# A change to a kernel

A Trainium2 kernel in raw Bass. Each change is traced through the code before it is run; then its result is given, and at the end why.

## The inputs

From the reference program:

~~~python
kernel_name = 'mk_conv_preact_d2_conv_nhwc192_r2_d35baf'
~~~

The reference program's inputs, by name, type and shape:

~~~text
x: float32 [2, 128, 128, 96]
L0_conv_w_qkv: float32 [1, 1, 96, 288]
L0_conv_b_qkv: float32 [288]
L0_conv_w_dw: float32 [3, 3, 1, 288]
L0_conv_b_dw: float32 [288]
L0_conv_temperature: float32 [1, 4, 1, 1]
L0_conv_w_out: float32 [1, 1, 96, 96]
L0_conv_b_out: float32 [96]
~~~

## The kernel

This version passes the check below. Parts that the changes do not touch are left out, as marked.

~~~python
from contextlib import ExitStack
import concourse.bass as bass
from concourse import mybir
ALU = mybir.AluOpType
ACT = mybir.ActivationFunctionType
X = mybir.AxisListType.X
F32 = mybir.dt.float32
F16 = mybir.dt.float16
BF16 = mybir.dt.bfloat16
I32 = mybir.dt.int32
U32 = mybir.dt.uint32
P = 128
B, H, W, C = 2, 128, 128, 96
# ... lines 14 to 16 left out
GN = 32
GC = C // GN
TAPS = [(dy, dx) for dy in range(3) for dx in range(3)]
WSCALE = 1024.0
# ... lines 21 to 23 left out
KK = 9
MR = MC * KK
HM, WM = W - 2, C - 2
# ... lines 27 to 34 left out
CW = 5 * CK
# ... lines 36 to 40 left out
SLAB = 16
# ... lines 42 to 55 left out
        last = nc.vector.bn_stats(stats[:, g, bass.ds(q, 1), :].rearrange("p a s -> p (a s)"),
                                  img[:, bass.ds(row, QROWS), GC * g:GC * g + GC])
    return last
def group_stats_local(nc, c, stats, part, dev):
    parts = stats[:, :, 0:NQ, :].rearrange("p g q (e s) -> p g (q e) s", s=3)
    m, v = parts[:, :, :, 1], parts[:, :, :, 2]
    c.then_wait(nc.vector.tensor_reduce(part[:, 0, :], m, X, ALU.add))
    nc.vector.tensor_reduce(part[:, 1, :], v, X, ALU.add)
    c.then_wait(nc.vector.tensor_scalar(part[:, 0, :], part[:, 0, :], 0.5 / NQ, None, ALU.mult))
    c.then_wait(nc.vector.tensor_tensor(dev[:], m, part[:, 0, :].unsqueeze(2).to_broadcast([P, GN, 2 * NQ]),
                                        ALU.subtract))
    c.then_wait(nc.vector.tensor_tensor(dev[:], dev[:], dev[:], ALU.mult))
    c.then_wait(nc.vector.tensor_reduce(part[:, 2, :], dev[:], X, ALU.add))
    c.then_wait(nc.vector.scalar_tensor_tensor(part[:, 1, :], part[:, 2, :], float(QROWS * GC // 2),
                                               part[:, 1, :], ALU.mult, ALU.add))
    c.then_wait(nc.vector.tensor_scalar(part[:, 1, :], part[:, 1, :], 1.0 / (H * GC), None, ALU.mult))
def group_stats(nc, dve, c, stats, dev, part, ps, mom, ready, summed, rooted):
    group_stats_local(nc, c, stats, part, dev)
    c.then_wait(nc.vector.tensor_copy(part[:, 3, :], part[:, 0, :]))
# ... lines 75 to 77 left out
    c.then_wait(nc.vector.tensor_tensor(part[:, 0, :], part[:, 0, :], mom[:, 0, :], ALU.subtract))
    c.then_wait(nc.vector.tensor_tensor(part[:, 0, :], part[:, 0, :], part[:, 0, :], ALU.mult))
    c.then_wait(nc.vector.tensor_tensor(part[:, 1, :], part[:, 1, :], part[:, 0, :], ALU.add))
# ... lines 81 to 83 left out
def group_stats_sums(nc, pe, k, part, ps, ready, summed):
    for step, line in ((0, 3), (1, 1)):
        pe.wait_ge(ready, step + 1)
        nc.tensor.matmul(ps[:, step, :], k["mean_ones"][:, :], part[:, line, :], start=True,
# ... lines 88 to 91 left out
def channel_moments(nc, dve, c, k, part, mom, mom_c, ps, ps_col, sems):
    group_stats(nc, dve, c, k["stats"], k["dev"], part, ps, mom, sems["stat_ready"], sems["stat_summed"],
                sems["stat_rooted"])
    c.then_wait(nc.vector.tensor_copy(mom_c[0:1].rearrange("p m (g j) -> p m g j", j=GC),
                                      mom[0:1].unsqueeze(3).to_broadcast([1, 2, GN, GC])))
    dve.sem_inc(sems["mom_row"], 1)
    dve.wait_ge(sems["mom_col"], 1)
    nc.vector.tensor_scalar(k["mom_t"][:, 0:1], ps_col[0:C, 0:1], -1.0, None, ALU.mult)
    c.then_wait(nc.vector.tensor_copy(k["mom_t"][:, 1:2], ps_col[0:C, 1:2]))
    dve.sem_inc(sems["mom_col"], 1)
def channel_moments_sums(nc, pe, k, part, mom_c, ps, ps_col, sems):
    group_stats_sums(nc, pe, k, part, ps, sems["stat_ready"], sems["stat_summed"])
    pe.wait_ge(sems["mom_row"], 1)
    for j in range(2):
        last = nc.tensor.matmul(ps_col[0:C, j:j + 1], mom_c[0:1, j, :], k["ident"][0:1, 0:1], start=True, stop=True)
    last.then_inc(sems["mom_col"], 1)
# ... lines 108 to 111 left out
def stack_rest(eng, hi, lo, wc, sem):
    by_dx = lambda t, lines, dx: t[lines].rearrange("p (a b) o -> p a b o", b=3)[:, :, dx, :]
    for dx in range(3):
        for dst, src in ((wc[32 * dx:32 * dx + 32], by_dx(hi, slice(64, C), dx)),
                         (wc[C + dx:C + dx + 1], by_dx(hi, slice(C, CV), dx)),
                         (wc[C + 3 + dx:C + 4 + dx], by_dx(lo, slice(C, CV), dx))):
            eng.dma_start(dst, src).then_inc(sem, 16)
def prepare(nc, k, ins, x, img, att_sems):
    BLOCK = 4 * C
    with ExitStack() as ctx:
        sb = lambda n, s, d: ctx.enter_context(nc.sbuf_tensor(n, s, d))
# ... lines 123 to 126 left out
        dw = sb("dw", [KK + 1, 3 * C], F32)
        dw_qk = sb("dw_qk", [KK + 1, 2 * C], F32)
# ... lines 129 to 133 left out
        half_dw = sb("half_dw", [C, 3, KK + 1], F32)
# ... lines 135 to 142 left out
        part = sb("p_part", [P, 4, GN], F32)
        mom = sb("p_mom", [P, 2, GN], F32)
        mom_c = sb("p_mom_c", [1, 2, C], F32)
# ... lines 146 to 149 left out
        zeroed, made, rounded, turned, dve_own, split, stacked, stacked_c, lined, moved, diag_a, folded = (
# ... lines 151 to 155 left out
        dw_t = ps_t[0:C, 3 * CV:3 * CV + 3 * (KK + 1)].rearrange("p (b t) -> p b t", b=3)
# ... lines 157 to 180 left out
        def _(pool):
            nc.gpsimd.memset(k["ident"][:, :], 0.0).then_inc(zeroed, 1)
            pool.wait_ge(zeroed, 1)
            nc.gpsimd.affine_select(k["ident"][:, :], k["ident"][:, :], [[-1, P]], ALU.not_equal, 1.0,
# ... lines 185 to 194 left out
            tap = lambda u: half_dw[:, :, u:KK:3]
# ... lines 196 to 202 left out
            nc.gpsimd.tensor_tensor(diag_w[:, 1], k["ident"][0:C, 0:C].unsqueeze(1).to_broadcast([C, 12, C]),
# ... lines 204 to 207 left out
            for i, op in ((1, ALU.add), (2, ALU.subtract)):
                at = 3 * i + 1
                nc.gpsimd.tensor_tensor(v_bias[:, at:at + 1], v_bias[:, at:at + 1], half_dw[:, 2, KK:KK + 1], op
# ... lines 211 to 221 left out
            for j in range(6):
                h, g = divmod(j, 3)
                at = (slice(None), slice(4 * g, 4 * g + 4), slice(C * h, C * h + C))
                pool.wait_ge(rounded, j + 1)
# ... lines 226 to 229 left out
            nc.gpsimd.memset(k["zeros"][:, :], 0.0)
# ... lines 231 to 239 left out
            nc.gpsimd.affine_select(k["same_block"][:, :], k["same_block"][:, :], [[-MC, KK], [0, MC]],
# ... lines 241 to 248 left out
            nc.gpsimd.affine_select(k["same_block"][:, :], k["same_block"][:, :], [[MC, KK], [0, MC]],
                                    ALU.is_ge, 0.0, base=MC - 1, channel_multiplier=-1)
        @block.vector
        def _(dve):
# ... lines 253 to 257 left out
            channel_moments(nc, dve, c, k, part, mom, mom_c, sums, ps_col, att_sems)
        @block.scalar
        def _(act):
            act.dma_start(w_aug[0:C, :], ins["w_qkv"].rearrange("a b c o -> (a b c) o")).then_inc(weights_in, 16)
            act.dma_start(w_aug[C:CV, :], ins["b_qkv"].rearrange("(a o) -> a o", a=1)).then_inc(weights_in, 16)
            act.dma_start(dw[0:KK, :], ins["w_dw"].rearrange("a b c o -> (a b c) o")).then_inc(weights_in, 16)
            act.dma_start(dw[KK:KK + 1, :], ins["b_dw"].rearrange("(a o) -> a o", a=1)).then_inc(weights_in, 16)
# ... lines 265 to 268 left out
            for i in range(2):
                nc.scalar.activation(of_half(b_mid[:, i, :]), by_half(b_row[:, 0:2 * C]), ACT.Copy,
                                     scale=(0.5 - i) * WSCALE)
            act.wait_ge(turned, 1)
            nc.scalar.activation(half_dw[:], dw_t, ACT.Copy, scale=0.5 * WSCALE)
            nc.scalar.activation(k["w_v"][:, :], ps_t[0:C, 2 * CV:3 * CV], ACT.Copy)
            for i, u in ((0, 0), (3, 2)):
                nc.scalar.activation(taps[:, :, 3 * i:3 * i + 3], dw_t[:, 0:2, u:KK:3], ACT.Copy, scale=WSCALE)
                nc.scalar.activation(k["taps_v"][:, 3 * i:3 * i + 3], dw_t[:, 2, u:KK:3], ACT.Copy, scale=WSCALE)
# ... lines 278 to 280 left out
            for t in range(12):
                last = nc.scalar.activation(diag_w[:, 0, t, :], k["ident"][0:C, 0:C], ACT.Identity,
                                            scale=taps[:, 0, t:t + 1])
                if t % 4 == 3:
                    last.then_inc(diag_a, 1)
            for j in range(6):
# ... lines 287 to 291 left out
                nc.scalar.activation(w_32[at], product, ACT.Copy).then_inc(rounded, 1)
            act.wait_ge(split, 6)
            stack_rest(act, wqk_hi, wqk_lo, k["wc"], stacked_c)
            group_stats_root(nc, act, k, sums, mom, att_sems["stat_summed"], att_sems["stat_rooted"])
        @block.tensor
        def _(pe):
            pe.wait_ge(zeroed, IDENT)
            pe.wait_ge(made, 1)
            rows = lambda n: k["ident"][0:n, 0:n]
# ... lines 301 to 303 left out
            for h in range(3):
                of = dw[:, 2 * C:3 * C] if h == 2 else dw_qk[:, C * h:C * h + C]
                last = nc.tensor.transpose(dw_t[:, h, :], of, rows(KK + 1))
            last.then_inc(turned, 1)
            pe.wait_ge(made, 2)
            for j in range(6):
# ... lines 310 to 314 left out
                last = nc.tensor.matmul(ps_w[j][0:CV, 0:BLOCK], w_t[:, h, :],
                                        diag_w[:, h, 4 * g:4 * g + 4, :].rearrange("p t o -> p (t o)"), start=True,
                                        stop=(g != 1), skip_group_check=True)
                if g == 1:
                    for i in range(2):
                        last = nc.tensor.matmul(ps_w[j][0:CV, 3 * C * i:3 * C * i + C], last_c[:, :],
                                                b_mid[:, i, C * h:C * h + C], start=False, stop=True,
                                                skip_group_check=True)
                last.then_inc(folded, 1)
            channel_moments_sums(nc, pe, k, part, mom_c, sums, ps_col, att_sems)
ATT_SEMS = ("stat_ready", "stat_summed", "stat_rooted", "a_dve", "padded", "ones_in", "turned", "normed", "v0_made",
            "v_made", "hi_done", "lo_done", "mom_row", "mom_col", "conv_done", "s_made", "t_made", "d_made", "y_made",
# ... lines 327 to 330 left out
def attention(nc, b, k, x, img, v_dram, x1_rows, x1_out, sems):
# ... lines 332 to 342 left out
    with ExitStack() as ctx:
        sb = lambda n, s, d: ctx.enter_context(nc.sbuf_tensor(f"{n}{b}", s, d))
# ... lines 345 to 351 left out
        part = sb("part", [P, GN], F32)
# ... lines 353 to 374 left out
        (stat_ready, stat_summed, stat_rooted, dve_own, padded, ones_in, turned, normed, v0_made, v_made, hi_done,
         lo_done, mom_row, mom_col, conv_done, s_made, t_made, d_made, y_made, qk_hi, qk_lo, gram_done, gram_out, att,
# ... lines 377 to 391 left out
        taps_of = lambda bank: bank[:, 0:3 * C].rearrange("p (t o) -> p t o", o=C)
        tail_of = lambda bank: bank[:, 3 * C:4 * C]
# ... lines 394 to 397 left out
        def _(sp):
# ... lines 399 to 405 left out
            def spread(u):
# ... lines 407 to 411 left out
                for dx in range(3):
                    sp.dma_start(flat(xc, u)[32 * dx:32 * dx + 32, 0:SLOT - dx], lo(2, dx)).then_inc(done, 16)
# ... lines 414 to 453 left out
        def _(pool):
# ... lines 455 to 460 left out
            def v_terms(u, which):
# ... lines 462 to 470 left out
                for i, (p_, q_, op) in enumerate(V_TERMS):
# ... lines 472 to 497 left out
        def _(dve):
            c = Count(dve, dve_own)
            dve.wait_ge(padded, 1)
            def first_terms():
                dve.wait_ge(normed, 2)
                out = vt[:, 0].rearrange("p (j i) x -> p i j x", i=4)
                for i, (p_, q_, op) in enumerate(V_TERMS):
# ... lines 505 to 531 left out
            def constants(u):
                plane_i, plane_f = k["plane_i"], k["plane_f"]
                if u == 2:
                    nc.vector.tensor_scalar(k["minus_ident"][:, :], k["ident"][:, :], -1.0, None, ALU.mult)
                elif u == 3:
                    nc.vector.tensor_copy(k["ident16"][:, :], k["ident"][:, :])
                elif u == 4:
                    nc.vector.tensor_copy(k["iota"][:, :], k["iota_i"][:, :])
                    nc.vector.tensor_copy(k["group_base"][:, :], plane_i[:, :])
                    nc.vector.tensor_reduce(k["own"][:, :], k["ident"][0:MR, 0:MR].rearrange("p (j d) -> p d j", d=MC),
# ... lines 542 to 547 left out
                elif u == 6:
                    nc.vector.tensor_scalar(k["group_base"][:, :], k["group_base"][:, :], plane_f[:, :], float(PLANE),
                                            ALU.subtract, ALU.mult)
                    for half_ in range(2):
                        last = nc.vector.tensor_scalar(k["own_block"][:, half_, :], k["iota"][:, 0:KK], -float(half_),
                                                       plane_f[:, :], ALU.add, ALU.is_equal)
                    c.then_wait(last)
                elif u == 7:
                    for s in range(KK):
# ... lines 557 to 559 left out
                elif u == 8:
                    nc.vector.tensor_scalar(k["first_part"][:, :], k["second_block"][:, :], -1.0, 1.0 / MC, ALU.mult,
                                            ALU.add)
                    nc.vector.tensor_scalar(k["iota_less"][:, :], k["iota"][:, 0:KK], -float(MC), None, ALU.add)
# ... lines 564 to 589 left out
            c.then_wait(nc.vector.tensor_tensor(diag[:], g_sum[:], k["ident"][0:C, 0:C].unsqueeze(1)
# ... lines 591 to 616 left out
            for r, i in enumerate(LINES):
# ... lines 618 to 661 left out
            def pivot_sum():
                c.then_wait(nc.vector.tensor_tensor(part[:, :], stat(0)[:, :, 0, 1], stat(0)[:, :, 1, 1], ALU.add))
# ... lines 664 to 667 left out
            def share(n, first, steps, j):
                i = n - first
                if 0 <= i < steps:
                    groups = range(GN * i // steps, GN * (i + 1) // steps)
# ... lines 672 to 674 left out
                    if i == steps - 1:
# ... lines 676 to 702 left out
        def _(act):
            def high(u):
# ... lines 705 to 711 left out
                nc.scalar.activation(xa[0:C, u % SLOTS, :, 1:W + 1], vt[:, u % 2], ACT.Identity, scale=mom_t[:, 1:2]
# ... lines 713 to 740 left out
            def lay_out(t):
                i, d = divmod(t, 3)
                by = k["taps_v"][:, t:t + 1]
                for to, of in ((k["wv_u"][:, t, 0:C], slice(0, C)), (k["wv_u"][:, t, C:WV], slice(0, WV - C)),
                               (k["wv_c"][:, i, 32 * d:32 * d + 32], slice(64, C))):
                    nc.scalar.activation(to, k["w_v"][:, of], ACT.Identity, scale=by)
# ... lines 747 to 781 left out
            for r, i in enumerate(LINES):
# ... lines 783 to 787 left out
            for n in range(UNITS):
# ... lines 789 to 791 left out
                nc.scalar.activation(side[:, n % 2, :, 0:C2], ps[n % 2][:, 1, 0:2 * C2].rearrange("p (j r) -> p j r", j=2), ACT.Copy, scale=1.0 / WSCALE
                                     ).then_inc(o_s, 1)
        @block.tensor
        def _(pe):
# ... lines 796 to 799 left out
            def turn(u):
# ... lines 801 to 805 left out
                for r in range(3 if u == UNITS - 1 else 4):
                    last = nc.tensor.transpose(ps_w[0:C, u % 2, r * W:r * W + W], img[:, 4 * u + 1 + r, :],
                                               k["ident"][:, :])
                last.then_inc(turned, 1)
            def conv(out, u, slot, j, lines, wa, wb, wc, ready=None):
                for i in lines:
# ... lines 812 to 815 left out
                    for dx in range(3):
                        mm(xa[:, slot, 4 * j + i, dx:dx + W], wa[:, 3 * i + dx, :], dx == 0, False)
                        mm(xb[:, slot, 4 * j + i, dx:dx + W], wb[:, 3 * i + dx, :], False, False)
# ... lines 819 to 824 left out
            def add_zeros(bank, n):
                for _ in range(n):
                    nc.tensor.matmul(bank[:, 0:2 * C2], k["zeros"][:, 0:P], k["zeros"][:, 0:2 * C2], start=True, stop=True)
            def conv_qk(n):
                bank = ps[n % 2]
                out = lambda i: bank[:, PLACE[i][0], C2 * PLACE[i][1]:C2 * PLACE[i][1] + C2]
# ... lines 831 to 834 left out
            def grams(n):
                pe.wait_ge(qk_lo, n + 1)
                for r in range(2):
                    for h in range(2):
                        v = qk[:, n % 4, r, :].rearrange("p (a o) -> p a o", a=2)[:, :, C * h:C * h + C]
                        last = nc.tensor.matmul(ps_g[0:C, C2 * h:C2 * h + C2], qk[:, n % 4, r, C * h:C * h + C], v,
                                                start=False, stop=False, skip_group_check=True)
                last.then_inc(gram_done, 1)
            rows_in(0)
            nc.tensor.transpose(ps_w[0:C, 1, 0:W], img[:, 0, :], k["ident"][:, :]).then_inc(turned, 1)
            turn(0)
            nc.tensor.matmul(ps_g[0:C, 0:2 * C2], k["zeros"][:, 0:C], k["zeros"][:, 0:2 * C2], start=True,
                             stop=False, skip_group_check=True)
# ... lines 848 to 850 left out
            for _ in range(12):
                nc.tensor.matmul(ps_g[0:C, 0:2 * C2], k["zeros"][:, 0:C], k["zeros"][:, 0:2 * C2], start=False,
                                 stop=False, skip_group_check=True)
# ... lines 854 to 865 left out
            nc.tensor.matmul(ps_g[0:C, 0:2 * C2], k["zeros"][:, 0:C], k["zeros"][:, 0:2 * C2], start=False,
                             stop=True, skip_group_check=True).then_inc(gram_done, 1)
# ... lines 868 to 870 left out
            for h in range(2):
                last = nc.tensor.transpose(ps[0][0:C, 0, C * h:C * h + C], gram[:, h, C:C2], k["ident"][0:C, 0:C])
# ... lines 873 to 875 left out
            for h in range(2):
                last = nc.tensor.transpose(ps[1][0:C, 0, C * h:C * h + C], g_sum[:, h, :], k["ident"][0:C, 0:C])
# ... lines 878 to 885 left out
            for i in LINES:
                for dx in range(3):
                    for bank, first in ((wide[i], 0), (rest[i], 32)):
                        nc.tensor.matmul(bank[:, C * dx:C * dx + C], k["wv_u"][:, 3 * i + dx, first:first + P], mix[:, :],
# ... lines 890 to 907 left out
            for n in range(1, UNITS):
# ... lines 909 to 917 left out
                if n == 17:
                    pe.wait_ge(pivot_in, 1)
                    nc.tensor.matmul(ps_s[:, 0, :], k["mean_ones"][:, :], part[:, :], start=True, stop=True
# ... lines 921 to 924 left out
def motif_grams(nc, b, k, img, x_after, f_dram, x1_rows, x1_out, att_sems, sems):
# ... lines 926 to 938 left out
    with ExitStack() as ctx:
        sb = lambda n, s, d: ctx.enter_context(nc.sbuf_tensor(f"{n}{b}", s, d))
# ... lines 941 to 950 left out
        part = sb("m_part", [P, 4, GN], F32)
# ... lines 952 to 960 left out
        sel = g_half[0:MG, 2, 0:6 * KK].rearrange("p (v j) -> p v j", j=KK)
        block_picks = sb("block_picks", [MG, 3, KK], F32)
        both = sb("both", [P, 2, 3, KK], F32)
        bank = [ctx.enter_context(nc.psum_tensor(f"ps_m{j}_{b}", [P, 512], F32)) for j in range(8)]
        acc, ps_hi, ps_lo = bank[0:4], bank[4:6], bank[6:8]
        ps_s, ps_t, ps_a = bank[7], bank[4:7], bank[0:2]
# ... lines 967 to 986 left out
        def _(sp):
            if b + 1 < B:
                for s_ in att_sems.values():
# ... lines 990 to 1023 left out
        def _(act):
            act.wait_ge(ready, 2)
            nc.scalar.activation(mom[:, 1, :], part[:, 1, :], ACT.Sqrt, bias=k["eps"][:, 0:1]).then_inc(rooted, 1)
# ... lines 1027 to 1035 left out
            def out(u):
                act.wait_ge(turn_hi, u + 1)
                for q, col in places(u):
                    if q >= 2:
                        act.wait_ge(chunk_done, q - 1)
                    last = nc.scalar.activation(columns(turned_hi[q % 2], col), six(ps_hi[u % 2]), ACT.Copy)
                last.then_inc(out_hi, 1)
# ... lines 1043 to 1049 left out
            for j in (0, 2):
                act.wait_ge(chunk_done, C // CHUNK + j // 2)
                nc.scalar.activation(g_half[:, 4 * j:4 * j + 4, :], acc[j][0:CW, 0:4 * CW]
# ... lines 1053 to 1061 left out
        def _(pe):
# ... lines 1063 to 1067 left out
            for j in range(4):
                nc.tensor.matmul(acc[j][:, 0:4 * CW], k["zeros"][:, 0:P], k["zeros"][:, 0:4 * CW], start=True,
                                 stop=False, skip_group_check=True)
            for _ in range(10):
                nc.tensor.matmul(acc[3][:, 0:4 * CW], k["zeros"][:, 0:P], k["zeros"][:, 0:4 * CW], start=False,
                                 stop=False, skip_group_check=True)
# ... lines 1074 to 1094 left out
            def gram(m, groups=range(MG)):
# ... lines 1096 to 1100 left out
                for g in groups:
                    a = (g * COLS + at) * CK
                    for t in (turned_hi[s], turned_lo[s]):
                        last = nc.tensor.matmul(acc[g // 4][:, CW * (g % 4):CW * (g % 4) + CW],
                                                turned_hi[s][0:HM, a:a + P], t[0:HM, a:a + CW], start=False, stop=False,
                                                skip_group_check=True)
# ... lines 1107 to 1109 left out
            def last_column():
                pe.wait_ge(out_hi, UNITS)
                pe.wait_ge(out_lo, UNITS)
                for j in range(3):
                    nc.tensor.matmul(ps_t[j][0:MR, 0:PER * MR], k["zeros"][:, 0:MR], k["zeros"][:, 0:PER * MR],
                                     start=True, stop=False, skip_group_check=True)
                for g in range(MG):
                    a = (g * COLS + WM - 1 - (C - CHUNK)) * CK
                    out = ps_t[g // PER][0:MR, (g % PER) * MR:(g % PER) * MR + MR]
                    for t in (turned_hi[1], turned_lo[1]):
                        nc.tensor.matmul(out.rearrange("r (p i j) -> r p i j", i=3, j=3), t[0:HM, a:a + MR],
                                         turned_hi[1][0:HM, a:a + MR].rearrange("x (j i p) -> x p i j", i=3, j=3),
                                         start=False, stop=False, skip_group_check=True)
# ... lines 1123 to 1132 left out
            for g in range(MG):
                if g in (0, 8):
                    pe.wait_ge(gram_out if g == 0 else gram_out2, 2)
                for j in range(3):
                    last = nc.tensor.matmul(ps_t[g // PER][0:MR, (g % PER) * MR:(g % PER) * MR + MR],
                                            g_half[:, g, CK * j:CK * j + MR], k["order3"][:, j, :],
                                            start=False, stop=(j == 2), skip_group_check=True)
# ... lines 1140 to 1150 left out
            nc.tensor.matmul(ps_a[0][0:MR, 0:MG * MC], k["ident"][0:MR, 0:MR],
# ... lines 1152 to 1156 left out
            nc.tensor.transpose(ps_a[1][0:MG, 0:MR], mn[:, :], k["ident"][0:MR, 0:MR]).then_inc(post_pe, 1)
            pe.wait_ge(picks, 1)
            nc.tensor.matmul(ps_s[:, 0:3 * KK], k["group_planes"][:, :],
# ... lines 1160 to 1162 left out
        def _(dve):
# ... lines 1164 to 1167 left out
            c.then_wait(nc.vector.tensor_scalar(part[:, 0, :], sums()[:, 0, :], 24.0 * per, None, ALU.mult))
            c.then_wait(nc.vector.tensor_tensor(part[:, 2, :], part[:, 0, :], part[:, 0, :], ALU.mult))
            c.then_wait(nc.vector.scalar_tensor_tensor(part[:, 1, :], sums()[:, 1, :], per, part[:, 2, :], ALU.mult,
                                                       ALU.subtract))
            dve.sem_inc(ready, 1)
            nc.vector.tensor_tensor(mom[:, 0, :], part[:, 0, :], k["pivot"][:, :], ALU.add)
# ... lines 1174 to 1194 left out
            def out(u):
                dve.wait_ge(turn_lo, u + 1)
                for q, col in places(u):
                    if q >= 2:
                        dve.wait_ge(chunk_done, q - 1)
                    last = nc.vector.tensor_scalar(columns(turned_lo[q % 2], col), six(ps_lo[u % 2]), 2.0, None,
                                                   ALU.mult)
                last.then_inc(out_lo, 1)
# ... lines 1203 to 1231 left out
                                                   img[:, SUM_ROWS * t + lo:SUM_ROWS * t + hi, :],
                                                   gain[:, g, :].unsqueeze(1).to_broadcast([P, hi - lo, C]), ALU.mult)
                c.then_wait(last)
                v = x_sum[:, q % 2, at:at + SUM_ROWS, :]
                nc.vector.tensor_tensor(v, v, mean_c[:, :].unsqueeze(1).to_broadcast([P, SUM_ROWS, C]), ALU.add
                                        ).then_inc(sum_done, 1)
            if b == 0:
                dve.wait_ge(x1_out, 16 * NQ)
            norm_half(0)
            norm_half(1)
            low_first(0)
            low_first(1)
            norm(1)
            if b > 0:
                own_gains()
            for u in range(UNITS):
                if u % NORM_EVERY == 0 and u // NORM_EVERY + 2 < PIECES:
                    norm(u // NORM_EVERY + 2)
                out(u)
                next_share(u)
                if b > 0 and u >= SUM_FIRST and (u - SUM_FIRST) % 2 == 0:
                    sum_rows((u - SUM_FIRST) // 2)
            for j in (1, 3):
                dve.wait_ge(chunk_done, C // CHUNK + j // 2)
                nc.vector.tensor_copy(g_half[:, 4 * j:4 * j + 4, :], acc[j][0:CW, 0:4 * CW]
                                      .rearrange("p (g r) -> p g r", r=CW)).then_inc(gram_out2 if j == 3 else gram_out, 1)
            for j in range(3):
                n = min(PER, MG - PER * j)
                third = slice(PER * j, PER * j + n)
                dve.wait_ge(post_pe, 3 + j + 1)
                c.then_wait(nc.vector.tensor_tensor(
                    g_all[:, third, :], ps_t[j][0:MR, 0:n * MR].rearrange("p (g r) -> p g r", r=MR),
                    k["same_block"][:, :].unsqueeze(1).to_broadcast([MR, n, MR]), ALU.mult))
                last = nc.vector.tensor_reduce(blk[:, third, :], g_all[:, third, :]
                                               .rearrange("p g (j d) -> p g d j", d=MC), X, ALU.add)
            c.then_wait(last)
            own8 = k["own"][:, :].unsqueeze(1).to_broadcast([MR, MG, MC])
            iota8 = k["iota_less"][0:MR, 0:MC].unsqueeze(1).to_broadcast([MR, MG, MC])
            c.then_wait(nc.vector.tensor_tensor(tmp[:], blk[:], own8, ALU.mult))
            dve.sem_inc(pick_pe, 1)
            dve.wait_ge(post_pe, 7)
            c.then_wait(nc.vector.scalar_tensor_tensor(
                d2[:], blk[:], -2.0, ps_a[0][0:MR, 0:MG * MC].rearrange("p (g d) -> p g d", d=MC), ALU.mult, ALU.add))
            c.then_wait(nc.vector.tensor_reduce(mn[:, :], d2[:], X, ALU.min))
            c.then_wait(nc.vector.tensor_tensor(d2[:], d2[:], mn[:, :].unsqueeze(2).to_broadcast([MR, MG, MC]),
                                                ALU.is_equal))
            c.then_wait(nc.vector.tensor_tensor(tmp[:], iota8, d2[:], ALU.mult))
            c.then_wait(nc.vector.tensor_reduce(mn[:, :], tmp[:], X, ALU.min))
            dve.sem_inc(pick_pe, 1)
            dve.wait_ge(post_pe, 8)
            c.then_wait(nc.vector.tensor_copy(nnt, ps_a[1][0:MG, 0:MR]))
            u, ge, ku, kui, t1, t2 = (sel[:, j, :] for j in range(6))
            cu, in_plane, cm = (block_picks[:, j, :] for j in range(3))
            jj = k["iota"][0:MG, 0:KK]
            jj_less = k["iota_less"][0:MG, 0:KK]
            c.then_wait(nc.vector.tensor_reduce(u, nnt.rearrange("p (j d) -> p j d", d=MC), X, ALU.max))
            c.then_wait(nc.vector.tensor_tensor(eq2.rearrange("p (j d) -> p j d", d=MC),
                                                nnt.rearrange("p (j d) -> p j d", d=MC),
                                                u.unsqueeze(2).to_broadcast([MG, KK, MC]), ALU.is_equal))
            c.then_wait(nc.vector.tensor_reduce(cm, eq2.rearrange("p (j d) -> p j d", d=MC), X, ALU.add))
            c.then_wait(nc.vector.tensor_tensor(t1, u, jj_less, ALU.subtract))
            c.then_wait(nc.vector.tensor_scalar(ge, t1, 0.0, None, ALU.is_ge))
            c.then_wait(nc.vector.tensor_scalar(t1, t1, float(KK), None, ALU.add))
            c.then_wait(nc.vector.scalar_tensor_tensor(ku, ge, -float(KK), t1, ALU.mult, ALU.add))
            c.then_wait(nc.vector.scalar_tensor_tensor(cu, ge, -1.0, jj, ALU.add, ALU.add))
            c.then_wait(nc.vector.tensor_scalar(t1, ku, 3.0, None, ALU.is_ge))
            c.then_wait(nc.vector.tensor_scalar(t2, ku, 6.0, None, ALU.is_ge))
            c.then_wait(nc.vector.tensor_tensor(kui, t1, t2, ALU.add))
            c.then_wait(nc.vector.scalar_tensor_tensor(in_plane, kui, float(C - 3), ku, ALU.mult, ALU.add))
            dve.sem_inc(picks, 1)
            dve.wait_ge(picks_spread, 1)
            c.then_wait(nc.vector.tensor_tensor(
                both[:], ps_s[:, 0:3 * KK].rearrange("p (v j) -> p v j", j=KK)
                .unsqueeze(1).to_broadcast([P, 2, 3, KK]),
                k["own_block"][:].unsqueeze(2).to_broadcast([P, 2, 3, KK]), ALU.mult))
            c.then_wait(nc.vector.tensor_reduce(k["pick"][:], both[:], X, ALU.add))
def motif_terms(nc, b, k, x, f_dram, out, gram_sems, att_sems):
    R = SLAB
    N = SLABS
    SLOTS = 4
# ... lines 1312 to 1318 stand in the diff
        near = sb("near", [P, SLOTS, NR * C], F32)
        near2 = sb("near2", [P, SLOTS, NR * C], F32)
        fc = sb("fc", [P, SLOTS, R * C], F32)
        done_rows = sb("done_rows", [P, SLOTS, R * C], F32)
# ... lines 1323 to 1329 stand in the diff
            mom = sb("t_mom", [P, 2, GN], F32)
            mom_c = sb("t_mom_c", [1, 2, C], F32)
        scale = sb("scale", [P, KK], F32)
        index = sb("index", [P, 2, 2, N], I32)
        acc = [ctx.enter_context(nc.psum_tensor(f"acc{s}_{b}", [P, R // BR, 512], F32)) for s in range(2)]
        next_sums = acc[1][:, 0, 0:2 * GN].rearrange("p (a g) -> p a g", g=GN)
        next_col = acc[1][:, 1, 0:2]
        (own, scaled, indexed, edged, prod_v, prod_p, rm_done, rnd_done, over_done, acc_done, out_ready, last_rows) = (
            sem(n) for n in ("t_dve", "scaled", "indexed", "edged", "prod_v", "prod_p", "rm_done",
                             "rnd_done", "over_done", "acc_done", "out_ready", "last_rows"))
        stored, near_in, near2_in, fc_in = ([sem(f"{n}{j}_") for j in range(SLOTS)]
                                            for n in ("stored", "near_in", "near2_in", "fc_in"))
        moved = [sem(f"moved{s}_") for s in range(2)]
        steps = [(2 * m + s, sh) for m in range(N // 2) for sh in range(KK) for s in range(2)]
        number = {st: n for n, st in enumerate(steps)}
        on_pool = [False for i, sh in steps]
        LAST = (N - 2, N - 1)
        after = {i: number[(i, KK - 1)] + 1 for i in range(N)}
        landings = lambda i: 16 * sum(1 if j < 2 else 2 for j in range(i % SLOTS, i + 1, SLOTS))
        last_row = lambda i: min(R * i + R - 1, HM - 1)
        def product_made(eng, n):
            eng.wait_ge(prod_p if on_pool[n] else prod_v, sum(p == on_pool[n] for p in on_pool[:n + 1]))
        def product_inputs(eng, n):
            i, sh = steps[n]
            s = i % SLOTS
            if sh == 0:
                eng.wait_ge(near_in[s], landings(i))
                eng.wait_ge(fc_in[s], 16 * (i // SLOTS + 1))
                eng.wait_ge(edged, 2 if i == N - 1 else 1)
            else:
                eng.wait_ge(moved[i % 2], 16 * (8 * (i // 2) + sh))
            if n >= PRODS:
                eng.wait_ge(over_done, n - PRODS + 1)
        def product(vec, n):
            i, sh = steps[n]
            s, (dy, dx) = i % SLOTS, TAPS[sh]
            fv = fc[:, s, :].rearrange("p (r c) -> p r c", c=C)[:, :, dx:dx + WM]
            nv = near[:, s, :].rearrange("p (r c) -> p r c", c=C)[:, 2 - dy:2 - dy + R, 0:WM]
            return vec.tensor_tensor(prod[:, n % PRODS], fv, nv, ALU.mult)
        def run(i):
            a = (first_row(i) - (R * i - 2)) * C
            return slice(a, a + (last_row(i) - first_row(i)) * C + WM)
        def part_run(i, h):
            a, mid = run(i).start, run(i).start + HALF * C
            return slice(a, mid) if h == 0 else slice(mid, run(i).stop)
        out_p = out[b].rearrange("y x c -> y (x c)")
        block = ctx.enter_context(nc.Block())
        @block.sync
        def _(sp):
            def load_rows(dst, src, i, sem_):
                sp.dma_start(dst[:, i % SLOTS, :], src[:, R * i * C:(R * i + R) * C]).then_inc(sem_[i % SLOTS], 16)
            if b + 1 < B:
                for s_ in gram_sems.values():
                    sp.sem_clear(s_)
            for i in range(2):
                load_rows(fc, f_dram, i, fc_in)
            for n, (i, sh) in enumerate(steps):
                if sh >= 1:
                    if sh == 1:
                        sp.wait_ge(near2_in[i % SLOTS], landings(i))
                    product_made(sp, n - 2)
                    sp.dma_start(near[MC - sh:P:MC, i % SLOTS, run(i)], near2[MC - sh:P:MC, i % SLOTS, run(i)]
                                 ).then_inc(moved[i % 2], 16)
                if sh == 5 and i + 2 < N:
                    if i >= 2:
                        product_made(sp, number[(i - 2, KK - 1)])
                        product_made(sp, number[(i - 2, KK - 2)])
                    load_rows(fc, f_dram, i + 2, fc_in)
                if sh == 7 and i in LAST:
                    sp.wait_ge(stored[i % SLOTS], 16 * (i // SLOTS))
                    sp.dma_start(done_rows[:, i % SLOTS, :], out_p[:, R * i * C:(R * i + R) * C]).then_inc(last_rows, 16)
            for i in LAST:
                for h in range(2):
                    sp.wait_ge(out_ready, LAST[0] + 2 * (i - LAST[0]) + h + 1)
                    rows = slice((R * i + R // 2 * h) * C, (R * i + R // 2 * h + R // 2) * C)
                    sp.dma_start(out_p[:, rows], done_rows[:, i % SLOTS, R // 2 * C * h:R // 2 * C * (h + 1)]
                                 ).then_inc(last_rows, 16)
            sp.wait_ge(last_rows, 16 * 3 * len(LAST))
            for j in range(SLOTS):
                sp.wait_ge(stored[j], 16 * (N // SLOTS - sum(i % SLOTS == j for i in LAST)))
        @block.gpsimd
        def _(pool):
            def gather(i, second, cells, h=0):
                s = i % SLOTS
                pool.indirect_dma_start(
                    (near2 if second else near)[:, s, cells], None, f_dram.rearrange("y (e o) -> (y e) o", o=1),
                    bass.IndirectOffsetOnAxis(ap=index[:, second, h, i:i + 1], axis=0)
                ).then_inc((near2_in if second else near_in)[s], 16)
            def add_out(i):
                pool.wait_ge(out_ready, i + 1)
                pool.dma_start(out_p[:, R * i * C:(R * i + R) * C], done_rows[:, i % SLOTS, :], accum_op=ALU.add
                               ).then_inc(stored[i % SLOTS], 16)
            nc.gpsimd.memset(near[:, 0, 0:2 * C], 0.0).then_inc(edged, 1)
            pool.wait_ge(indexed, 1)
            for second in range(2):
                gather(0, second, run(0))
                gather(1, second, run(1))
            pool.wait_ge(indexed, 2)
            for n, (i, sh) in enumerate(steps):
                if sh in (1, 3, 5, 7) and i + 2 < N:
                    product_made(pool, n)
                    if sh == 1 and i + 2 == N - 1:
                        nc.gpsimd.memset(near[:, (i + 2) % SLOTS, R * C:NR * C], 0.0).then_inc(edged, 1)
                    h = sh // 2 % 2
                    gather(i + 2, sh // 4, part_run(i + 2, h), h)
                if i >= 2 and sh == 2:
                    add_out(i - 2)
                if on_pool[n]:
                    product_inputs(pool, n)
                    product(nc.gpsimd, n).then_inc(prod_p, 1)
        @block.vector
        def _(dve):
            c = Count(dve, own)
            pick = k["pick"]
            c.then_wait(nc.vector.scalar_tensor_tensor(offset[:, :], pick[:, :, 0], float(PLANE), pick[:, :, 1],
                                                       ALU.mult, ALU.add))
            for h in range(2):
                nc.vector.scalar_tensor_tensor(index[:, :, h, :], offset[:, :].unsqueeze(2).to_broadcast([P, 2, N]),
                                               float(HALF * C * h),
                                               k["row_base"][:, :].unsqueeze(1).to_broadcast([P, 2, N]), ALU.add,
                                               ALU.add).then_inc(indexed, 1)
            c.then_wait(nc.vector.tensor_scalar(scale[:, :], k["second_block"][:, :], pick[:, 1, 2:3], None,
                                                ALU.mult))
            nc.vector.scalar_tensor_tensor(scale[:, :], k["first_part"][:, :], pick[:, 0, 2:3], scale[:, :],
                                           ALU.mult, ALU.add).then_inc(scaled, 1)
            dve.wait_ge(scaled, 1)
            if b + 1 < B:
                channel_moments(nc, dve, c, k, part, mom, mom_c, next_sums, next_col, att_sems)
# ... lines 1458 to 1466 stand in the diff
                if n < len(steps) and not on_pool[n]:
                    product_inputs(dve, n)
                    product(nc.vector, n).then_inc(prod_v, 1)
                if n >= LAG:
                    overshoot(n - LAG)
            dve.wait_ge(last_rows, 16 * len(LAST))
            for i in LAST:
                dve.wait_ge(acc_done, after[i])
                v = done_rows[:, i % SLOTS, :].rearrange("p (m c) -> p m c", c=BR * C)
                for h in range(2):
                    half = slice(R // BR // 2 * h, R // BR // 2 * (h + 1))
                    nc.vector.tensor_tensor(v[:, half], v[:, half], acc[i % 2][:, half, 0:BR * C], ALU.add
                                            ).then_inc(out_ready, 1)
        @block.scalar
        def _(act):
            def finish(i):
                act.wait_ge(acc_done, after[i])
                if i >= SLOTS:
                    act.wait_ge(stored[i % SLOTS], 16 * (i // SLOTS))
                nc.scalar.activation(done_rows[:, i % SLOTS, :].rearrange("p (m c) -> p m c", c=BR * C),
                                     acc[i % 2][:, :, 0:BR * C], ACT.Copy).then_inc(out_ready, 1)
            act.wait_ge(scaled, 1)
            if b + 1 < B:
                group_stats_root(nc, act, k, next_sums, mom, att_sems["stat_summed"], att_sems["stat_rooted"])
            for n, (i, sh) in enumerate(steps):
                product_made(act, n)
                if n >= 2:
                    act.wait_ge(rnd_done, n - 1)
                nc.scalar.activation(rnd_m[:, n % 2], prod[:, n % PRODS], ACT.Identity,
                                     bias=k["plus_round"][:, 0:1], scale=scale[:, sh:sh + 1]).then_inc(rm_done, 1)
                act.wait_ge(rm_done, n + 1)
                if n >= RNDS:
                    act.wait_ge(acc_done, n - RNDS + 1)
                nc.scalar.activation(rnd[:, n % RNDS], rnd_m[:, n % 2], ACT.Identity,
                                     bias=k["minus_round"][:, 0:1]).then_inc(rnd_done, 1)
                if i >= 2 and sh == 0:
# ... lines 1503 to 1511 stand in the diff
                    if i == 1 and b + 1 < B:
                        pe.wait_ge(att_sems["mom_col"], 2)
# ... lines 1514 to 1531 stand in the diff
              for b in range(B)]
    x1_rows = [out[b].rearrange("y x c -> y (x c)") for b in range(B)]
    ins = dict(w_qkv=w_qkv, b_qkv=b_qkv, w_dw=w_dw, b_dw=b_dw, temperature=temperature, w_out=w_out, b_out=b_out)
    with ExitStack() as ctx:
        sb = lambda n, s, d: ctx.enter_context(nc.sbuf_tensor(n, s, d))
        k = dict(
            ident=sb("ident", [P, P], F32), minus_ident=sb("minus_ident", [P, P], BF16),
            zeros=sb("zeros_k", [P, 4 * CW], BF16), mean_ones=sb("mean_ones", [P, P], F32),
            eps=sb("eps", [P, 1], F32), plus_round=sb("plus_round", [P, 1], F32),
            minus_round=sb("minus_round", [P, 1], F32), group_planes=sb("group_planes", [MG, P], F32),
            own_block=sb("own_block", [P, 2, KK], F32), pick=sb("pick", [P, 2, 3], F32),
            same_head=sb("same_head", [C, C], F32), same_block=sb("same_block", [MR, MR], F32),
            order3=sb("order3", [CW, 3, MR], F32), ident16=sb("ident16", [P, P], F16), own=sb("own8", [MR, MC], F32), iota=sb("iota", [P, 32], F32),
            group_base=sb("group_base", [P, 1], F32), plane_f=sb("plane_f", [P, 1], F32),
            iota_less=sb("iota_less", [P, KK], F32), own_big=sb("own_big", [MR, MG, MC], F32),
            row_base=sb("row_base", [P, SLABS], F32), second_block=sb("second_block", [P, KK], F32), first_part=sb("first_part", [P, KK], F32),
            temp=sb("temp", [HH, 2], F32), w_out=sb("w_out_s", [HH, 2, C], F32), b_out=sb("b_out_s", [1, C], F32),
            wa=sb("wa", [P, 12, 2 * C], F16), wb=sb("wb", [P, 12, 2 * C], F16), wc=sb("wc", [XCR, 4, 2 * C], F16),
            ones_v=sb("ones_v", [6, SLOT], F16), edge=sb("edge", [XCR, W], F16),
            stats=sb("stats", [P, GN, NQ + 1, 6], F32), dev=sb("dev", [P, GN, 2 * NQ], F32),
            wv_u=sb("wv_u", [C, 12, WV], F32), wv_c=sb("wv_c", [C, 4, XCR], F32),
            last_row=sb("last_row", [1, 2, XCR], F32), minus_low=sb("minus_low", [P, 1], F32),
            mom_t=sb("mom_t", [C, 2], F32), plane_i=sb("plane_i", [P, 1], I32), iota_i=sb("iota_i", [P, 32], I32),
            w_v=sb("w_v", [C, CV], F32), taps_v=sb("taps_v", [C, 12], F32),
            pivot=sb("pivot", [P, GN], F32), sums=sb("sums", [P, 2, 2, GN], F32),
        )
        x1_out = ctx.enter_context(nc.semaphore("x1_out"))
        gram_sems = {n: ctx.enter_context(nc.semaphore(n)) for n in GRAM_SEMS}
        att_sems = {n: ctx.enter_context(nc.semaphore(n)) for n in ATT_SEMS}
        for b in range(B):
            with nc.sbuf_tensor(f"img{b}", [P, H, C], F32) as img:
                if b == 0:
                    prepare(nc, k, ins, x, img, att_sems)
                attention(nc, b, k, x, img, v_dram[b], x1_rows[b], x1_out, att_sems)
                motif_grams(nc, b, k, img, x[b + 1] if b + 1 < B else None, f_dram[b], x1_rows[b], x1_out, att_sems,
                            gram_sems)
            motif_terms(nc, b, k, x, f_dram[b], out, gram_sems, att_sems)
_INS = ["x", "L0_conv_w_qkv", "L0_conv_b_qkv", "L0_conv_w_dw", "L0_conv_b_dw", "L0_conv_temperature",
        "L0_conv_w_out", "L0_conv_b_out"]
def kernel(**inputs):
    import numpy as np
    import concourse.bacc as bacc
    from concourse import mybir as my
    from concourse.bass_utils import run_bass_kernel_spmd
    nc = bacc.Bacc("TRN2", target_bir_lowering=False, num_devices=1)
    arrays, args = {}, []
    for name in _INS:
        a = np.ascontiguousarray(inputs[name])
        arrays[f"in_{name}"] = a
        args.append(nc.dram_tensor(f"in_{name}", a.shape, my.dt.from_np(a.dtype), kind="ExternalInput").ap())
    out = nc.dram_tensor("out_0", (B, H, W, C), F32, kind="ExternalOutput").ap()
    build(nc, *args, out)
    r = run_bass_kernel_spmd(nc, [arrays], core_ids=[0])
    return r.results[0]["out_0"]
~~~

## The check

Each version is built for the chip and then run in the instruction-level simulator with its race detector on. The run must end, and the outputs must be finite and agree with the reference within bounds. A version can fail by a data race, a semaphore race, a deadlock, NaN or inf, wrong values, a read of memory that it has not written, or a refusal by the build. The simulator fills memory that was never written with NaN and refuses most reads of bytes that still belong to an earlier tile.

## Change 1, to the kernel above

~~~diff
--- before.py
+++ after.py
@@ -1312,7 +1312,7 @@
     NR = R + 2
     BR = 4
     HALF = NR // 2
-    PRODS, RNDS = 4, 3
+    PRODS, RNDS, OVERS = 4, 4, 3
     with ExitStack() as ctx:
         sb = lambda n, s, d: ctx.enter_context(nc.sbuf_tensor(f"{n}{b}", s, d))
         sem = lambda n: ctx.enter_context(nc.semaphore(f"{n}{b}"))
@@ -1323,7 +1323,7 @@
         prod = sb("prod", [P, PRODS, R, WM], F32)
         rnd_m = sb("rnd_m", [P, 2, R, WM], F32)
         rnd = sb("rnd", [P, RNDS, R, WM], F32)
-        over = sb("over", [P, 2, R, WM], BF16)
+        over = sb("over", [P, OVERS, R, WM], BF16)
         offset = sb("offset", [P, 2], F32)
         if b + 1 < B:
             part = sb("t_part", [P, 4, GN], F32)
@@ -1458,9 +1458,9 @@
             def overshoot(n):
                 sh = steps[n][1]
                 dve.wait_ge(rnd_done, n + 1)
-                if n >= 2:
-                    dve.wait_ge(acc_done, n - 1)
-                nc.vector.scalar_tensor_tensor(over[:, n % 2], prod[:, n % PRODS], scale[:, sh:sh + 1],
+                if n >= OVERS:
+                    dve.wait_ge(acc_done, n - OVERS + 1)
+                nc.vector.scalar_tensor_tensor(over[:, n % OVERS], prod[:, n % PRODS], scale[:, sh:sh + 1],
                                                rnd[:, n % RNDS], ALU.mult, ALU.is_lt).then_inc(over_done, 1)
             LAG = 2
             for n in range(len(steps) + LAG):
@@ -1503,9 +1503,12 @@
                     finish(i - 2)
         @block.tensor
         def _(pe):
-            for n, (i, sh) in enumerate(steps):
+            def out(n, m):
+                i, sh = steps[n]
                 dx = TAPS[sh][1]
-                bank = acc[i % 2]
+                return acc[i % 2][:, m, 0:BR * C].rearrange("p (r c) -> p r c", c=C)[:, :, dx:dx + WM]
+            def rounded(n):
+                i, sh = steps[n]
                 if sh == 0:
                     if i == 0 and b + 1 < B:
                         channel_moments_sums(nc, pe, k, part, mom_c, next_sums, next_col, att_sems)
@@ -1514,18 +1517,26 @@
                     if i >= 2:
                         pe.wait_ge(out_ready, i - 1)
                     for m in range(R // BR):
-                        nc.tensor.matmul(bank[:, m, 0:BR * C], k["zeros"][:, 0:P], k["zeros"][:, 0:BR * C],
+                        nc.tensor.matmul(acc[i % 2][:, m, 0:BR * C], k["zeros"][:, 0:P], k["zeros"][:, 0:BR * C],
                                          start=True, stop=False, skip_group_check=True)
-                o = lambda m: bank[:, m, 0:BR * C].rearrange("p (r c) -> p r c", c=C)[:, :, dx:dx + WM]
                 pe.wait_ge(rnd_done, n + 1)
                 for m in range(R // BR):
-                    nc.tensor.matmul(o(m), k["ident"][:, :], rnd[:, n % RNDS, BR * m:BR * m + BR, :], start=False,
+                    nc.tensor.matmul(out(n, m), k["ident"][:, :], rnd[:, n % RNDS, BR * m:BR * m + BR, :], start=False,
                                      stop=False, skip_group_check=True)
+            def excess(n):
                 pe.wait_ge(over_done, n + 1)
                 for m in range(R // BR):
-                    last = nc.tensor.matmul(o(m), k["minus_ident"][:, :], over[:, n % 2, BR * m:BR * m + BR, :],
-                                            start=False, stop=(sh == KK - 1), skip_group_check=True)
+                    last = nc.tensor.matmul(out(n, m), k["minus_ident"][:, :], over[:, n % OVERS, BR * m:BR * m + BR, :],
+                                            start=False, stop=(steps[n][1] == KK - 1), skip_group_check=True)
                 last.then_inc(acc_done, 1)
+            rounded(0)
+            for n in range(len(steps)):
+                ahead = n + 1 < len(steps) and steps[n + 1][1] > 0
+                if ahead:
+                    rounded(n + 1)
+                excess(n)
+                if n + 1 < len(steps) and not ahead:
+                    rounded(n + 1)
 def build(nc, x, w_qkv, b_qkv, w_dw, b_dw, temperature, w_out, b_out, out):
     f_dram = [nc.dram_tensor(f"f_planes{b}", (H, PLANE), F32).ap() for b in range(B)]
     v_dram = [[nc.dram_tensor(f"v_{n}{b}", (r, (H // 4 - SLOTS) * SLOT), F16).ap() for n, r in (("a", P), ("b", P), ("c", C))]
~~~

### Trace

1. The diff, hunk by hunk.
 - 1312: `RNDS` goes from 3 to 4, and the new `OVERS` is 3.
 - 1323: `rnd` gets a fourth slot through `RNDS`, and `over` goes from 2 to 3 slots.
 - 1458: `overshoot` uses `n % OVERS` and waits on `acc_done` at `n - OVERS + 1` from n = 3.
 - 1503 and 1514: the PE loop is split into `rounded(n)` and `excess(n)`. It touches PSUM `acc[0]`, `acc[1]` and the semaphores `rnd_done`, `over_done`, `acc_done`, `out_ready`, `mom_col`. `rounded(n+1)` runs before `excess(n)` when step n+1 has sh > 0.

2. Which steps run ahead? `steps` lists (2m, sh), (2m+1, sh), then the next sh.
 - First trips: `rounded(0)`. At n=0 the next step is (1,0), so `ahead` is false and the order is `excess(0)`, `rounded(1)`.
 - At n=1 the next step is (0,1): `rounded(2)`, `excess(1)`.
 - Middle, n=17 = (1,8): the next step is (2,0), so `excess(17)` runs before `rounded(18)`.
 - Last, n=71 with N = 8: `n + 1 < len(steps)` is false, so only `excess(71)` runs.
 - Each step gets one call of each function.

3. Does the reordering break accumulation? Adjacent steps inside a pair use different `acc[i % 2]`, so the order inside each bank stays rounded, excess, rounded, excess. The start=True zero matmuls of step 18 come after `excess(17)` and write `acc[0]`, whose last excess was step 16. They still wait on `out_ready` >= 1, which `finish(0)` supplies after `acc_done` >= 17. Slab 1 gives the same with `out_ready` >= 2. The stop flag reads `steps[n][1]`, so it belongs to the step being closed.

4. Is reuse of `rnd` safe? ACT at step n writes slot n % 4 after `act.wait_ge(acc_done, n - RNDS + 1)`. At n=4 that is 1, so `excess(0)` is complete. PE matmuls complete in program order, so `rounded(0)` has read the slot. `excess(0)` waited for `over_done` >= 1, so VectorE has also finished reading `rnd` slot 0. At n=71 the wait is 68, which covers step 67, the last user of slot 3.

5. Is reuse of `over` safe? `overshoot(3)` waits on `acc_done` >= 1 and writes slot 0, last read by `excess(0)`. `overshoot(71)` waits for 69, and slot 2 was last read by step 68. `prod` slot 0 is rewritten at n=4 after `over_done` >= 1. That includes the ACT read, because `overshoot(0)` waited for `rnd_done` >= 1.

6. Can PE running ahead deadlock? `rounded(n+1)` needs `rnd_done` n+2. That needs `acc_done` n-2, `over_done` n-2 for the product, and a move by SP that waits on products up to n-1. VectorE issues product n+1 before overshoot n-1, and overshoot n-1 needs `acc_done` n-3. None of these needs `excess(n)`. `finish(i-2)` sits after the rounding of step (i,0). At i=2 it needs `acc_done` 17, available before `rounded(18)`. At b=0 the moments work is inside `rounded(0)` and `rounded(1)`, both in the old order relative to `excess(0)`. No cycle appears.

7. Are the operands legal? The PE operands keep their dtypes and shapes: fp32 `rnd` with fp32 `ident`, BF16 `over` with `minus_ident`. Output width is 4 × 94 columns inside a 384-column span of one bank. The semaphore set is unchanged.

8. Does the larger SBUF set fit? One slot of R × WM fp32 is 16·94·4 = 6016 bytes, and one `over` slot is 3008. Growth is 9024 bytes per partition. `img` is released before `motif_terms`. The local tensors at b=0:
 - `near` and `near2`: 2 × 4·18·96·4 = 55296
 - `fc` and `done_rows`: 2 × 4·16·96·4 = 49152
 - `prod` 24064, `rnd_m` 12032, `rnd` 24064, `over` 9024
 - `part`, `mom`, `mom_c`, `scale`, `index`, `offset`: 512 + 256 + 768 + 36 + 128 + 8 = 1708

 The sum is 175340.

9. The persistent `k` is live too. Some constants are not printed and must be inferred from their uses.
 - `near[MC - sh:P:MC]` up to sh = 8 gives MC = 8, hence MR 72 and MG 16.
 - Three windows of 72 at step CK in 5·CK give CK = 24, CW = 120.
 - Slices `first:first + P` with first = 32 give WV = 160.
 - `wc[C + 3 + dx]` gives XCR = 102, and the bias row gives CV = 97.
 - The factor `24.0 * per` beside `QROWS * GC // 2` would fit QROWS 16, NQ 8, which is a guess.
 - Eight lines of 130 give SLOT about 1040.

10. Sizes in `k`:
 - `wa` + `wb` 9216, `wc` 1536, `wv_u` 7680, `wv_c` 1632, `last_row` 816
 - with NQ = 8, `stats` 32·9·24 = 6912, `dev` 2048
 - `ident` 512, `minus_ident` 256, `ident16` 256, `mean_ones` 512, `group_planes` 512, `zeros` 960
 - `order3` 864, `same_head` 384, `same_block` 288, `own_big` 512
 - `w_out` 768, `b_out` 384, `w_v` 388
 - `ones_v` about 2080, `edge` 256
 - `pivot` + `sums` 640, `iota` + `iota_i` 256
 - `own_block` 72, `pick` 24, `own` 32, `iota_less` 36, `row_base` 32, `second_block` + `first_part` 72, `taps_v` 48, and `eps`, the two rounding constants, `group_base`, `plane_f`, `temp`, `minus_low`, `mom_t`, `plane_i` 44

 The parts come to 9216+1536+7680+1632+816 = 20880; +8960 = 29840; +3008 = 32848; +2048 = 34896; +1540 = 36436; +2336 = 38772; +896 = 39668; +360 = 40028.

11. The total is 175340 + 40028 = 215368 bytes. The Trainium skill's SBUF page gives 224 KiB active less 16 KiB of DMA-descriptor scratch, about 208 KiB or 212992 bytes. The excess is 2376 bytes. The kernel issues Pool DMAs, so the scratch is in use. The old total, 206344, fits with 6648 to spare, less than the 9024 added. Even with `ones_v` counted as zero the sum is 213288, still above. Only a smaller `stats` would rescue it: NQ = 4 would save 4096 bytes, but that is not the NQ guessed from the factor 24. Any alignment padding only adds.

12. Weighing. The pipeline change is ordered at every reused slot, so no race or deadlock is expected. The space total is the single finding, and it is met when the tensors of `motif_terms` at b=0 are allocated, before anything runs. It rests on inferred constants and a margin of about 2 KiB. The forecast is a refusal by the build for lack of SBUF.

Verdict before the run: the build refuses it (chance of passing: 30 in 100).

### Result

The version passed the check. It also gave the right result on a Trainium2 chip.

## Why change 1 passed

A near version deadlocked:

~~~text
DeadlockException: Deadlock detected!
simulate(): machine quiescent with 49 timeline(s) still parked — deadlock:
  core 0 I-10496: parked on SemWait { wait: SyncWait { sync_type: semaphore, id: 194, ant_name: Some("prod_v0"), wait_mode: sem_ge_imm, wait_value: Some(1), wait_reg: None }, receive_overhead_ns: 0 }
  core 0 I-10680: parked on SemWait { wait: SyncWait { sync_type: semaphore, id: 194, ant_name: Some("prod_v0"), wait_mode: sem_ge_imm, wait_value: Some(3), wait_reg: None }, receive_overhead_ns: 8 }
[cut]
~~~

From that version to this one:

~~~diff
--- before.py
+++ after.py
@@ -1511,4 +1511,8 @@
                 i, sh = steps[n]
                 if sh == 0:
+                    if i == 0 and b + 1 < B:
+                        channel_moments_sums(nc, pe, k, part, mom_c, next_sums, next_col, att_sems)
+                    if i == 1 and b + 1 < B:
+                        pe.wait_ge(att_sems["mom_col"], 2)
                     if i >= 2:
                         pe.wait_ge(out_ready, i - 1)
~~~

The easiest place to break was the PE stream, whose loop body became `rounded` and `excess`. At b=0, VectorE must finish `channel_moments` before product 0. It needs the PE sums and then `dve.wait_ge(sems["mom_col"], 1)`. `channel_moments_sums(...)` stands in `rounded(0)` ahead of `pe.wait_ge(rnd_done, n + 1)`, so the PE supplies them before it needs any product.

The near version lacks that call. `prod_v0` therefore never reaches 1. The printed waits for 1 and 3 fit `product_made(sp, n - 2)` and `product_made(pool, n)` at n=2. That pairing is likely, since the message names no engine.

The near version also lacks `pe.wait_ge(att_sems["mom_col"], 2)`. It holds the start=True zero matmuls of step 1 off `acc[1]`, where `next_sums` and `next_col` live. Its separate removal was not run. `excess(0)`, which waits for VectorE's later `over_done`, also precedes `rounded(1)`.

By the code, `excess(n)` still waits for `over_done`. `rnd` is reused after `acc_done` reaches n-3, and `over` after n-2. The TensorE page says that MATMULs start and complete in program order, so these counts cover the earlier reads. The guard `steps[n + 1][1] > 0` keeps `excess(17)` before `rounded(18)`.

The trace in hindsight. Step 11 went wrong: "The excess is 2376 bytes". The additions in steps 8 to 10 recount correctly, to 175340 and 40028. Their inputs are not all facts. NQ = 8 and `SLOT` about 1040 were guessed from uses, and the SBUF page's "≈208 KiB usable" was treated as the builder's exact limit.

The pass shows that a constant or the limit differs; it does not show which. Even without `ones_v` the claimed excess was only 296 bytes, too little for such inputs. Step 11's "Only a smaller `stats` would rescue it" was therefore unsupported too: a slightly higher limit or another inferred constant would also do. What the printed code did give was growth of 9024 bytes; it did not give the total. Step 12 should have let the traced ordering outweigh this sum.

Step 6 mentioned the moments work in one clause. It did not follow why VectorE needs the `channel_moments_sums` call before product 0, and the near version deadlocks without that call. It also did not follow the `mom_col` wait or the overlap of `next_sums` with `acc[1]`. The slot and wait counts in steps 3 to 6 stand.

To carry over. When an engine's loop is split into functions to run ahead, check that one-time work inside its first trips, here the moment sums and the `mom_col` wait, still precedes the waits that depend on it. Do not forecast a refusal for space from a total that exceeds an approximate limit by about 2 KiB and rests on inferred constants.
